# A change to a kernel

A Trainium2 kernel in raw Bass. Each change is traced through the code before it is run; then its result is given, and at the end why.

## The inputs

From the reference program:

~~~python
kernel_name = 'mk_conv_seq_d1_conv_nhwc128_r4_9134ee'
~~~

The reference program's inputs, by name, type and shape:

~~~text
x: float32 [8, 16, 128, 32]
L0_conv_g1: float32 [32]
L0_conv_b1: float32 [32]
L0_conv_qkv_w: float32 [32, 96]
L0_conv_qkv_b: float32 [96]
L0_conv_rpb: float32 [441, 4]
L0_conv_proj_w: float32 [32, 32]
L0_conv_proj_b: float32 [32]
L0_conv_g2: float32 [32]
L0_conv_b2: float32 [32]
L0_conv_fc1_w: float32 [32, 128]
L0_conv_fc1_b: float32 [128]
L0_conv_fc2_w: float32 [128, 32]
L0_conv_fc2_b: float32 [32]
~~~

## The kernel

This version passes the check below.

~~~python
from contextlib import ExitStack
import concourse.bass as bass
from concourse import mybir
B, H, W, C = 8, 16, 128, 32
HEADS, HD = 4, 8
WH, WW, SHIFT = 4, 32, 2
TOK = WH * WW
GW = W // WW
NG = H // WH
WPI = GW * NG
NWIN = B * WPI
NGRP = B * NG
F = 4 * C
HTOK = HEADS * TOK
IMG = WPI * C
SCALE = HD ** -0.5
EPS = 1e-5
NPART = 3
SLOT_PARTS = ((0, 0, 0, 1, 2, 1), (2, 1, 0, 0, 0, 1))
NSLOT = len(SLOT_PARTS[0])
KROWS = HD * NSLOT
MROWS = 2
HALF = WPI // 2 * TOK
_WIDTHS = dict(g1=1, b1=1, g2=1, b2=1, qkb=1, qks=1, fc1b=1, fc2b=1, colscale=128, wqk=256, wv=128,
               ident=128, flip=128, vb=1, wp=128, pb=C, mask=3 * 128, w1=GW * F, w2=C)
PCOL, _at = {}, 0
for _n, _w in _WIDTHS.items():
    PCOL[_n] = (_at, _at + _w)
    _at += _w
NPCOL = _at
ONES_BF16 = 1 + 0x3F80 / 2 ** 23
LEAD = 8
EXP_LAG, AV_LAG = 3, 4
HEAD_STEPS = 8
POOL_WINDOWS = (1, 5, 7, 9, 11, 13, 15)
NPROB = 8
LOOPS = 3
BODY = 2 * WPI
TAIL_STEPS = 8
def swin_kernel(nc, x, params, rel1, rel2, scratch, out):
    fp32, bf16 = mybir.dt.float32, mybir.dt.bfloat16
    ALU, ACT, AX = mybir.AluOpType, mybir.ActivationFunctionType, mybir.AxisListType
    with ExitStack() as ctx:
        def sb(name, shape, dt=fp32):
            return ctx.enter_context(nc.sbuf_tensor(name, shape, dt))
        def sem(name):
            return ctx.enter_context(nc.semaphore(name))
        X = sb("X", [128, NWIN * C])
        par = sb("par", [128, NPCOL])
        def P(name):
            a, b = PCOL[name]
            return par[:, a:b]
        rel_i = sb("rel_i", [128, 4, HTOK], bf16)
        rel_j = sb("rel_j", [128, 4, HTOK])
        ident_b = sb("ident_b", [128, 128], bf16)
        wqk_c = sb("wqk_c", [128, 256])
        wqk = sb("wqk_s", [128, 256])
        wv = sb("wv_s", [128, 128])
        w1 = sb("w1_s", [128, GW * F])
        b1wide = sb("b1wide", [128, 128])
        qk_bias = sb("qk_bias", [128, 1])
        v_bias = sb("v_bias", [128, 128])
        pb = sb("pb_full", [128, C])
        f_bias = sb("f_bias", [128, 1])
        neghalf = sb("neghalf", [128, WPI])
        q_rows = sb("q_rows", [128, 2, HEADS * WPI * TOK], bf16)
        k_rows = sb("k_rows", [128, 2, HEADS * WPI * TOK], bf16)
        parts = sb("parts", [128, 2, NPART, 2 * 512], bf16)
        rest = sb("rest", [128, 2, 512])
        ssum = sb("ssum", [128, 2, WPI])
        mean = sb("mean", [128, 2, WPI])
        vsum = sb("vsum", [128, 2, WPI])
        var = sb("var", [128, 2, WPI])
        rstd = sb("rstd", [128, 2, WPI])
        xc = sb("xc", [128, 2, IMG])
        sq = sb("sq", [128, 2, IMG])
        yn = sb("yn", [128, 2, IMG])
        yT = sb("yT", [128, 2, 512])
        va = sb("va", [128, 2, WPI * HEADS * 32])
        negm = sb("negm", [128, 2, HEADS * GW])
        m_hi = sb("m_hi", [HEADS * GW, 2, 128], bf16)
        m_mid = sb("m_mid", [HEADS * GW, 2, 128], bf16)
        prob = sb("prob", [128, NPROB, HTOK])
        oT = sb("oT", [128, 2, 512])
        rec = sb("rec", [128, GW * HEADS])
        onorm = sb("onorm", [128, 128])
        onT = sb("onT", [128, 128])
        hT = k_rows[:, 0, :].bitcast(fp32).rearrange("p (w n) -> p w n", n=512)
        mT2 = sb("mT2", [128, 512])
        res = sb("res", [128, 2, IMG])
        def bank(name):
            return ctx.enter_context(nc.psum_tensor(name, [128, 512], fp32))
        ps1 = [bank("ps1a"), bank("ps1b")]
        ps2 = [bank("ps2a"), bank("ps2b")]
        pav = bank("pav")
        pch = bank("pch")
        pst = [bank("pst0"), bank("pst1")]
        d_x0, d_x1, d_xr, d_par, d_rel = sem("d_x0"), sem("d_x1"), sem("d_xr"), sem("d_par"), sem("d_rel")
        d_scr, d_out = sem("d_scr"), [sem("d_out0"), sem("d_out1")]
        d_mrow = [sem("d_mrow0"), sem("d_mrow1")]
        d_qk = [sem("d_qk0"), sem("d_qk1")]
        w_ready, b_ps, b_ready, rel_ready, zero_ready = (sem("w_ready"), sem("b_ps"), sem("b_ready"),
                                                         sem("rel_ready"), sem("zero_ready"))
        pb_ps, pb_ready = sem("pb_ps"), sem("pb_ready")
        credits_ready, rel_ps, ident_ready = sem("credits_ready"), sem("rel_ps"), sem("ident_ready")
        sum_done, mean_done, xc_done, sq_done, var_done = (sem("sum_done"), sem("mean_done"), sem("xc_done"),
                                                           sem("sq_done"), sem("var_done"))
        veps_done, rstd_done, yn_done, xpb_done = sem("veps_done"), sem("rstd_done"), sem("yn_done"), sem("xpb_done")
        yTp_done, yT_done, qk_done, hi_done, rest_done = (sem("yTp_done"), sem("yT_done"), sem("qk_done"),
                                                          sem("hi_done"), sem("rest_done"))
        mid_done, lo_done, vp_done, va_done = sem("mid_done"), sem("lo_done"), sem("vp_done"), sem("va_done")
        s1_done, max_done = sem("s1_done"), sem("max_done")
        mT_done, mhi_done, mmid_done = sem("mT_done"), sem("mhi_done"), sem("mmid_done")
        s2_done, dve_biased = sem("s2_done"), sem("dve_biased")
        s2_copied, pool_biased = sem("s2_copied"), sem("pool_biased")
        exp_done, av_done = sem("exp_done"), sem("av_done")
        oT_done, otok_done, rec_done, on_done = sem("oT_done"), sem("otok_done"), sem("rec_done"), sem("on_done")
        onTp_done, onT_done, proj_done, x2_done = (sem("onTp_done"), sem("onT_done"), sem("proj_done"),
                                                   sem("x2_done"))
        fc1_done, gelu_done = sem("fc1_done"), sem("gelu_done")
        fc2_done, mT2_done, mlp_done, res_done = sem("fc2_done"), sem("mT2_done"), sem("mlp_done"), sem("res_done")
        CREDIT = {max_done: 2, av_done: 4, s2_done: 2 * WPI, mT_done: 2,
                  d_scr: 2 * 96, d_mrow[0]: 32, d_mrow[1]: 32, d_qk[0]: 2 * 32, d_qk[1]: 2 * 32, lo_done: 2,
                  rest_done: 2, va_done: 2, oT_done: 1, otok_done: 2, x2_done: 1, yTp_done: 2, vp_done: 2,
                  gelu_done: 4, fc2_done: 2, mT2_done: 1, res_done: 1, mlp_done: 1,
                  d_out[0]: 16, d_out[1]: 16}
        def after(eng, s, count):
            if isinstance(count, int) and count <= 0:
                return
            eng.wait_ge(s, count + CREDIT.get(s, 0))
        def after_all(eng, *waits):
            values = [c + CREDIT.get(s, 0) for s, c in waits]
            values = [v if isinstance(v, int) else eng.to_reg(v) for v in values]
            for (s, c), v in zip(waits, values):
                if not isinstance(c, int) or c > 0:
                    eng.wait_ge(s, v)
        block = ctx.enter_context(nc.Block())
        def live(it, index, n):
            return not isinstance(it, int) or 0 <= index < n
        def staged(it, j, at, n):
            b = (j - at) // WPI + 2
            return [b] if (j - at) % WPI == 0 and b >= 2 and live(it, b, n) else []
        def drive(eng, step):
            for j in range(HEAD_STEPS):
                step(0, j)
            with eng.Fori(0, LOOPS) as it:
                for j in range(HEAD_STEPS, HEAD_STEPS + BODY):
                    step(it, j)
            for j in range(HEAD_STEPS + LOOPS * BODY, NWIN + TAIL_STEPS):
                step(0, j)
        def drive_images(eng, image):
            with eng.Fori(0, 2) as it:
                image(it, 1)
                image(it, 2)
            for b in range(5, B + 1):
                image(0, b)
        def norm_cols(it, n):
            return bass.ds((it * 2 + n) % B * IMG, IMG)
        def img_cols(it, b):
            return bass.ds(it * (2 * IMG) + b * IMG, IMG)
        def win_col(jw):
            g, wx = (jw // GW) % NG, jw % GW
            return wx * NG * TOK + g * TOK
        def max_bank(k):
            return pst[(1, 1, 0, 1)[k % NG]]
        def by_pool(jw):
            return jw % WPI in POOL_WINDOWS and jw < NWIN - LEAD
        def path_count(it, jw):
            if isinstance(it, int):
                return sum(by_pool(v) == by_pool(jw) for v in range(jw + 1))
            same = [w for w in range(WPI) if (w in POOL_WINDOWS) == by_pool(jw)]
            return it * (2 * len(same)) + jw // WPI * len(same) + sum(w <= jw % WPI for w in same)
        def kind(jw):
            return 2 * ((jw // GW) % NG == NG - 1) + (jw % GW == GW - 1)
        @block.sync
        def _(sp):
            sp.dma_start(X[:, 0:IMG], x[:, 0:IMG]).then_inc(d_x0, 16)
            sp.dma_start(X[:, IMG:2 * IMG], x[:, IMG:2 * IMG]).then_inc(d_x1, 16)
            sp.dma_start(par[:, 0:PCOL["wp"][0]], params[:, 0:PCOL["wp"][0]]).then_inc(d_par, 16)
            sp.dma_start(par[:, PCOL["wp"][0]:], params[:, PCOL["wp"][0]:]).then_inc(d_par, 16)
            for t, src in enumerate((rel1, rel2)):
                for y in range(WH):
                    runs = bass.AP(src.tensor, (y * HEADS * WH) * (2 * WW - 1),
                                   [[1, WW], [2 * WW - 1, HEADS * WH], [1, WW]])
                    sp.dma_start(prob[WW * y:WW * (y + 1), t, :].rearrange("p (a c) -> p a c", c=WW),
                                 runs).then_inc(d_rel, 16)
            sp.dma_start(X[:, 2 * IMG:], x[:, 2 * IMG:]).then_inc(d_xr, 16)
            sp.wait_ge(credits_ready, 1)
            def scatter_parts(it, b):
                after_all(sp, (d_qk[0], it * 64 + 32 * (b - 1)), (d_qk[1], it * 64 + 32 * (b - 1)))
                for part, done in enumerate((hi_done, mid_done, lo_done)):
                    after(sp, done, it * 4 + 2 * (b + 1))
                    for qk in range(2):
                        rows = slice(64 * qk, 64 * qk + 64)
                        slots = [i for i, own in enumerate(SLOT_PARTS[qk]) if own == part]
                        every = slots[1] - slots[0] if len(slots) > 1 else 1
                        src = parts[rows, b % 2, part:part + 1, :].to_broadcast([64, len(slots), 2 * 512])
                        dst = scratch[b % 2, qk, :, :, slots[0]:slots[-1] + 1:every, :] \
                            .rearrange("w r s n -> (w r) s n")
                        sp.dma_start(dst, src).then_inc(d_scr, 16)
            def gather_rows(it, b):
                after_all(sp, (d_scr, it * 192 + 96 * (b + 1)),
                          (s2_done, it * 32 + 16 * (b - 1)))
                for w in range(2):
                    for qk, rows in enumerate((q_rows, k_rows)):
                        dst = rows[0:KROWS, b % 2, :].rearrange("p (h w n) -> p h w n", h=HEADS, w=2)[:, :, w, :]
                        src = scratch[b % 2, qk, w].rearrange("(h d) s n -> (d s) h n", h=HEADS)
                        sp.dma_start(dst, src).then_inc(d_qk[w], 16)
            scatter_parts(0, 0)
            sp.wait_ge(zero_ready, 3)
            gather_rows(0, 0)
            scatter_parts(0, 1)
            sp.wait_ge(zero_ready, 5)
            with sp.Fori(0, LOOPS) as it:
                for b in range(2):
                    gather_rows(it, b + 1)
                    scatter_parts(it, b + 2)
            gather_rows(0, 7)
            def store(it, b):
                after(sp, res_done, it * 2 + b + 1)
                sp.dma_start(out[:, bass.ds(it * (2 * IMG) + b * IMG, IMG)], res[:, b % 2, :]).then_inc(d_out[b], 16)
            with sp.Fori(0, B // 2) as it:
                for b in range(2):
                    store(it, b)
            for b in range(2):
                after(sp, d_out[b], 16 * (B // 2))
        @block.gpsimd
        def _(pool):
            for s, n in CREDIT.items():
                if n:
                    pool.sem_inc(s, n)
            pool.sem_inc(credits_ready, 5)
            pool.memset(neghalf[:], -0.5).then_inc(zero_ready, 1)
            pool.wait_ge(zero_ready, 1)
            def fill_rows(b):
                pool.memset(k_rows[:, b, :].bitcast(fp32), ONES_BF16).then_inc(zero_ready, 1)
                pool.memset(q_rows[:, b, :].bitcast(fp32), 0.0).then_inc(zero_ready, 1)
            fill_rows(0)
            def center(it, n):
                xs = X[:, norm_cols(it, n)].rearrange("p (w c) -> p w c", c=C)
                pool.wait_ge(mean_done, it * 2 + n + 1)
                if n >= 2:
                    pool.wait_ge(yn_done, it * 2 + n - 1)
                pool.tensor_tensor(xc[:, n % 2, :].rearrange("p (w c) -> p w c", c=C), xs,
                                   mean[:, n % 2, :].unsqueeze(2).to_broadcast([128, WPI, C]),
                                   ALU.subtract).then_inc(xc_done, 1)
            def scale(it, n):
                v = lambda t: t[:, n % 2, :].rearrange("p (w c) -> p w c", c=C)
                pool.wait_ge(veps_done, it * 2 + n + 1)
                pool.tensor_tensor(rstd[:, n % 2, :], var[:, n % 2, :], neghalf[:], ALU.pow).then_inc(rstd_done, 1)
                pool.wait_ge(rstd_done, it * 2 + n + 1)
                after(pool, yTp_done, it * 2 + n - 1)
                pool.tensor_tensor(v(yn), v(xc), rstd[:, n % 2, :].unsqueeze(2).to_broadcast([128, WPI, C]),
                                   ALU.mult).then_inc(yn_done, 1)
            def low_part(it, b, p):
                after(pool, mid_done, it * 4 + 2 * b + p + 1)
                pool.tensor_tensor(parts[:, b % 2, 2, 512 * p:512 * (p + 1)], rest[:, p, :],
                                   parts[:, b % 2, 1, 512 * p:512 * (p + 1)], ALU.subtract).then_inc(lo_done, 1)
            def add_proj_bias(it, b):
                xs = X[:, img_cols(it, b)].rearrange("p (w c) -> p w c", c=C)
                pool.tensor_tensor(xs, xs, pb[:].unsqueeze(1).to_broadcast([128, WPI, C]),
                                   ALU.add).then_inc(xpb_done, 1)
            def bias_scores(it, j):
                pool.wait_ge(s2_copied, path_count(it, j))
                pool.tensor_tensor(prob[:, j % NPROB, :], prob[:, j % NPROB, :], rel_j[:, kind(j), :],
                                   ALU.add).then_inc(pool_biased, 1)
            pool.wait_ge(d_par, 32)
            pool.wait_ge(zero_ready, 3)
            center(0, 0)
            center(0, 1)
            scale(0, 0)
            pool.wait_ge(pb_ready, 1)
            add_proj_bias(0, 0)
            scale(0, 1)
            for p in range(2):
                low_part(0, 0, p)
            pool.wait_ge(lo_done, 2 + CREDIT[lo_done])
            fill_rows(1)
            pool.wait_ge(zero_ready, 5)
            for p in range(2):
                low_part(0, 1, p)
            pool.wait_ge(d_xr, 16)
            pool.wait_ge(rel_ready, 8)
            def step(it, j):
                b, w = j // WPI, j % WPI
                if by_pool(j) and live(it, j, NWIN):
                    bias_scores(it, j)
                if w == 6 and live(it, b + 1, B):
                    add_proj_bias(it, b + 1)
                for n in staged(it, j, 0, B + 2):
                    center(it, n)
                for n in staged(it, j, 3, B + 2):
                    scale(it, n)
                for p in range(2):
                    for n in staged(it, j, 13 + p, B):
                        low_part(it, n, p)
                if j == NWIN - 2:
                    center(0, B + 2)
                if j == NWIN:
                    center(0, B + 3)
                if j == NWIN + 1:
                    scale(0, B + 2)
            drive(pool, step)
            def image(it, b):
                if live(it, b + 3, B):
                    center(it, B + b + 3)
                if live(it, b + 2, B):
                    scale(it, B + b + 2)
            drive_images(pool, image)
        @block.vector
        def _(dve):
            def means(it, n, x2_count=None):
                if x2_count is not None:
                    after(dve, x2_done, x2_count)
                dve.tensor_reduce(ssum[:, n % 2, :], X[:, norm_cols(it, n)].rearrange("p (w c) -> p w c", c=C),
                                  AX.X, ALU.add).then_inc(sum_done, 1)
                dve.wait_ge(sum_done, it * 2 + n + 1)
                dve.tensor_scalar(mean[:, n % 2, :], ssum[:, n % 2, :], 1.0 / C, None, ALU.mult).then_inc(mean_done, 1)
            def variances(it, n):
                dve.wait_ge(sq_done, it * 2 + n + 1)
                dve.tensor_reduce(vsum[:, n % 2, :], sq[:, n % 2, :].rearrange("p (w c) -> p w c", c=C), AX.X,
                                  ALU.add).then_inc(var_done, 1)
                dve.wait_ge(var_done, it * 2 + n + 1)
                dve.tensor_scalar(var[:, n % 2, :], vsum[:, n % 2, :], 1.0 / C, EPS, ALU.mult,
                                  ALU.add).then_inc(veps_done, 1)
            dve.memset(va[:], 0.0).then_inc(w_ready, 1)
            dve.wait_ge(w_ready, 1)
            dve.memset(va[:].rearrange("p a (n c) -> p (a n) c", c=32)[:, :, HD:HD + 1], 1.0).then_inc(w_ready, 1)
            dve.wait_ge(d_x0, 16)
            means(0, 0)
            dve.wait_ge(d_x1, 16)
            means(0, 1)
            dve.wait_ge(d_par, 32)
            dve.tensor_tensor(wqk_c[:].rearrange("p (a n) -> p a n", a=2), P("wqk").rearrange("p (a n) -> p a n", a=2),
                              P("colscale").unsqueeze(1).to_broadcast([128, 2, 128]), ALU.mult).then_inc(w_ready, 1)
            dve.tensor_copy(b1wide[:], P("b1").to_broadcast([128, 128])).then_inc(w_ready, 1)
            dve.tensor_scalar(wv[:], P("wv"), P("g1"), None, ALU.mult).then_inc(w_ready, 1)
            dve.wait_ge(w_ready, 5)
            dve.tensor_scalar(wqk[:], wqk_c[:], P("g1"), None, ALU.mult).then_inc(w_ready, 1)
            dve.tensor_scalar(w1[:], P("w1"), P("g2"), None, ALU.mult).then_inc(w_ready, 1)
            dve.wait_ge(b_ps, 1)
            dve.scalar_tensor_tensor(qk_bias[:], P("qkb"), P("qks"), pst[0][:, 0:1], ALU.mult,
                                     ALU.add).then_inc(b_ready, 1)
            dve.tensor_scalar(v_bias[:], pst[0][:, 128:256], P("vb"), None, ALU.add).then_inc(b_ready, 1)
            dve.tensor_tensor(f_bias[:], pst[0][:, 256:257], P("fc1b"), ALU.add).then_inc(b_ready, 1)
            dve.wait_ge(pb_ps, 1)
            dve.tensor_tensor(pb[:], pst[0][:, 0:C], P("pb"), ALU.add).then_inc(pb_ready, 1)
            def remainder(it, b, p):
                after(dve, lo_done, it * 4 + 2 * (b - 1) + p + 1)
                dve.wait_ge(hi_done, it * 4 + 2 * b + p + 1)
                dve.scalar_tensor_tensor(rest[:, p, :], pst[1 - p][:], qk_bias[:],
                                         parts[:, b % 2, 0, 512 * p:512 * (p + 1)], ALU.add,
                                         ALU.subtract).then_inc(rest_done, 1)
            def row_max(it, j):
                if j % GW == 0:
                    after(dve, mT_done, it * 8 + j // GW - 1)
                dve.wait_ge(s1_done, it * 32 + j + 1)
                dve.tensor_reduce(negm[:, (j // GW) % 2, :].rearrange("p (h w) -> p h w", h=HEADS)[:, :, j % GW],
                                  ps1[j % 2][:].rearrange("p (h n) -> p h n", h=HEADS), AX.X, ALU.max,
                                  negate=True).then_inc(max_done, 1)
            def max_parts(it, k):
                after(dve, mT_done, it * 8 + k + 1)
                after(dve, d_mrow[k % 2], it * 128 + 32 * (k // 2))
                t = max_bank(k)[0:HEADS * GW, 0:128]
                dve.tensor_copy(m_hi[:, k % 2, :], t).then_inc(mhi_done, 1)
                dve.wait_ge(mhi_done, it * 8 + k + 1)
                dve.tensor_tensor(m_mid[:, k % 2, :], t, m_hi[:, k % 2, :], ALU.subtract).then_inc(mmid_done, 1)
            variances(0, 0)
            variances(0, 1)
            for p in range(2):
                remainder(0, 0, p)
            for t, dst in enumerate((rel_i, rel_j)):
                dve.wait_ge(rel_ps, t + 1)
                dve.tensor_copy(dst[:, 0, :], ps2[t][:]).then_inc(rel_ready, 1)
                for m in range(3):
                    a = PCOL["mask"][0] + 128 * m
                    dve.tensor_tensor(dst[:, m + 1, :].rearrange("p (h n) -> p h n", h=HEADS),
                                      ps2[t][:].rearrange("p (h n) -> p h n", h=HEADS),
                                      par[:, a:a + 128].unsqueeze(1).to_broadcast([128, HEADS, 128]),
                                      ALU.add).then_inc(rel_ready, 1)
                if t == 0:
                    for p in range(2):
                        remainder(0, 1, p)
            for j in range(LEAD):
                row_max(0, j)
                if j == 4:
                    max_parts(0, 0)
            dve.wait_ge(rel_ready, 8)
            dve.wait_ge(d_xr, 16)
            def step(it, j):
                b, w, k, i = j // WPI, j % WPI, j // GW, j % GW
                for n in staged(it, j, 0, B + 2):
                    means(it, n, it * 8 + k - 2)
                if live(it, j + LEAD, NWIN):
                    row_max(it, j + LEAD)
                if i == 0 and live(it, k + 1, NGRP):
                    max_parts(it, k + 1)
                if i == 1 and live(it, k - 2, NGRP):
                    after(dve, otok_done, it * 8 + k - 1)
                    o = pch[:].rearrange("p (n c) -> p n c", c=32)
                    dve.reciprocal(rec[:].unsqueeze(2), o[:, :, HD:HD + 1]).then_inc(rec_done, 1)
                    dve.wait_ge(rec_done, it * 8 + k - 1)
                    dve.tensor_tensor(onorm[:].rearrange("p (n d) -> p n d", d=HD), o[:, :, 0:HD],
                                      rec[:].unsqueeze(2).to_broadcast([128, GW * HEADS, HD]),
                                      ALU.mult).then_inc(on_done, 1)
                if not by_pool(j) and live(it, j, NWIN):
                    dve.wait_ge(s2_done, it * 32 + j + 1 + CREDIT[s2_done])
                    after(dve, av_done, it * 32 + j - NPROB + 1)
                    dve.tensor_tensor(prob[:, j % NPROB, :], ps2[j % 2][:], rel_j[:, kind(j), :],
                                      ALU.add).then_inc(dve_biased, 1)
                for n in staged(it, j, 2, B + 2):
                    variances(it, n)
                for p in range(2):
                    for n in staged(it, j, 11 + p, B):
                        remainder(it, n, p)
                if j == NWIN - 2:
                    means(0, B + 2, 3 * NG)
                if j == NWIN:
                    variances(0, B + 2)
                    means(0, B + 3, 4 * NG)
                if i == 3 and live(it, k - 2, NGRP):
                    dve.wait_ge(proj_done, it * 8 + k - 1)
                    dve.wait_ge(xpb_done, it * 2 + (k - 2) // NG + 1)
                    xs = X[:, bass.ds(it * (2 * IMG) + (k - 2) * GW * C, GW * C)]
                    dve.tensor_tensor(xs, xs, pch[:, 0:128], ALU.add).then_inc(x2_done, 1)
            drive(dve, step)
            def mlp_out(it, b):
                after(dve, fc2_done, it * 2 + b + 1)
                after(dve, mlp_done, it * 2 + b)
                dve.tensor_scalar(mT2[:], pav[:], P("fc2b"), None, ALU.add).then_inc(mT2_done, 1)
            def add_residual(it, b):
                dve.wait_ge(mlp_done, it * 2 + b + 1 + CREDIT[mlp_done])
                after(dve, d_out[b % 2], it * 16 + 16 * (b // 2))
                dve.tensor_tensor(res[:, b % 2, :], pch[:], X[:, img_cols(it, b)], ALU.add).then_inc(res_done, 1)
            def image(it, b):
                if live(it, b + 3, B):
                    means(it, B + b + 3, it * 8 + NG * (b + 4))
                mlp_out(it, b - 1)
                if live(it, b + 2, B):
                    variances(it, B + b + 2)
                add_residual(it, b - 1)
            drive_images(dve, image)
        @block.scalar
        def _(act):
            act.wait_ge(credits_ready, 2)
            def copy_yT(it, b):
                act.wait_ge(yTp_done, it * 2 + b + 1 + CREDIT[yTp_done])
                if b < B + 2:
                    after(act, vp_done, it * 2 + b - 1)
                else:
                    act.wait_ge(fc1_done, it * 8 + 4 * (b - B - 1))
                act.activation(yT[:, b % 2, :], pst[0][:], ACT.Copy).then_inc(yT_done, 1)
            def high_part(it, b, p):
                act.wait_ge(qk_done, it * 4 + 2 * b + p + 1)
                after(act, d_scr, it * 192 + 96 * (b - 1))
                act.activation(parts[:, b % 2, 0, 512 * p:512 * (p + 1)], pst[1 - p][:], ACT.Identity,
                               bias=qk_bias[:]).then_inc(hi_done, 1)
            def middle_part(it, b, p):
                act.wait_ge(rest_done, it * 4 + 2 * b + p + 1 + CREDIT[rest_done])
                act.activation(parts[:, b % 2, 1, 512 * p:512 * (p + 1)], rest[:, p, :],
                               ACT.Copy).then_inc(mid_done, 1)
            def square(it, n):
                act.wait_ge(xc_done, it * 2 + n + 1)
                act.activation(sq[:, n % 2, :], xc[:, n % 2, :], ACT.Square).then_inc(sq_done, 1)
            def values(it, b):
                act.wait_ge(vp_done, it * 2 + b + 1 + CREDIT[vp_done])
                after(act, av_done, it * 32 + 16 * (b - 1))
                act.activation(va[:, b % 2, :].rearrange("p (n c) -> p n c", c=32)[:, :, 0:HD],
                               pst[1][:].rearrange("p (n c) -> p n c", c=HD), ACT.Copy).then_inc(va_done, 1)
            def copy_s2(it, j):
                act.wait_ge(s2_done, it * 32 + j + 1 + CREDIT[s2_done])
                after(act, av_done, it * 32 + j - NPROB + 1)
                act.activation(prob[:, j % NPROB, :], ps2[j % 2][:], ACT.Copy).then_inc(s2_copied, 1)
            def exponential(it, j):
                act.wait_ge(pool_biased if by_pool(j) else dve_biased, path_count(it, j))
                act.activation(prob[:, j % NPROB, :], prob[:, j % NPROB, :], ACT.Exp).then_inc(exp_done, 1)
            def send_max(it, k):
                act.wait_ge(mmid_done, it * 8 + k + 1)
                g = k % NG
                for r, t in enumerate((m_hi, m_mid)):
                    dst = q_rows[KROWS + r:KROWS + r + 1, (k // NG) % 2, :] \
                        .rearrange("p (a g n) -> p a g n", g=NG, n=TOK)[:, :, g, :]
                    act.dma_start(dst, t[:, k % 2, :]).then_inc(d_mrow[k % 2], 16)
            act.wait_ge(d_par, 32)
            act.activation(ident_b[:], P("ident"), ACT.Copy).then_inc(ident_ready, 1)
            square(0, 0)
            square(0, 1)
            act.wait_ge(b_ready, 3)
            for b in range(2):
                copy_yT(0, b)
                for p in range(2):
                    high_part(0, b, p)
                for p in range(2):
                    middle_part(0, b, p)
            act.wait_ge(w_ready, 2)
            values(0, 0)
            send_max(0, 0)
            def gelu(it, b, w):
                act.wait_ge(fc1_done, it * 8 + 4 * b + w + 1)
                after(act, fc2_done, it * 2 + b - 1)
                act.activation(hT[:, 4 * (b % 2) + w, :], (ps1 + ps2)[w][:], ACT.Gelu,
                               bias=f_bias[:]).then_inc(gelu_done, 1)
            def step(it, j):
                b, w, k, i = j // WPI, j % WPI, j // GW, j % GW
                for n in staged(it, j, 8, B + 2):
                    copy_yT(it, n)
                if i == 0 and live(it, k - 2, NGRP):
                    act.wait_ge(av_done, it * 32 + GW * (k - 1) + CREDIT[av_done])
                    after(act, otok_done, it * 8 + k - 3)
                    act.activation(oT[:, k % 2, :], pav[:], ACT.Copy).then_inc(oT_done, 1)
                if i == 3 and live(it, k - 2, NGRP):
                    act.wait_ge(onTp_done, it * 8 + k - 1)
                    act.activation(onT[:], pch[:, 0:128], ACT.Copy).then_inc(onT_done, 1)
                if live(it, j - EXP_LAG, NWIN):
                    exponential(it, j - EXP_LAG)
                if by_pool(j) and live(it, j, NWIN):
                    copy_s2(it, j)
                if i == 1 and live(it, k + 1, NGRP):
                    send_max(it, k + 1)
                for n in staged(it, j, 1, B + 2):
                    square(it, n)
                for p in range(2):
                    for n in staged(it, j, 10 + p, B):
                        high_part(it, n, p)
                    for n in staged(it, j, 12 + p, B):
                        middle_part(it, n, p)
                if w == 4 and live(it, b + 1, B):
                    values(it, b + 1)
                if j in (NWIN - 1, NWIN + 1):
                    square(0, B + 2 + (j > NWIN))
                if j >= NWIN + EXP_LAG and j < NWIN + EXP_LAG + GW:
                    gelu(0, 0, j - NWIN - EXP_LAG)
            drive(act, step)
            def image(it, b):
                if live(it, b, B):
                    gelu(it, b, 0)
                    gelu(it, b, 1)
                if live(it, b + 1, B):
                    copy_yT(it, B + b + 1)
                if live(it, b + 3, B):
                    square(it, B + b + 3)
                if live(it, b, B):
                    gelu(it, b, 2)
                    gelu(it, b, 3)
            drive_images(act, image)
        @block.tensor
        def _(pe):
            pe.wait_ge(credits_ready, 3)
            pe.wait_ge(w_ready, 5)
            pe.matmul(pst[0][:, 0:1], wqk_c[:, 0:128], P("b1"), start=True, stop=True)
            pe.matmul(pst[0][:, 128:256], P("wv"), b1wide[:], start=True, stop=True)
            pe.matmul(pst[0][:, 256:257], P("w1")[:, 0:128], P("b2"), start=True, stop=True).then_inc(b_ps, 1)
            def transpose_y(it, b):
                if b < B:
                    after(pe, rest_done, it * 4 + 2 * b)
                else:
                    after(pe, rest_done, 2 * B)
                    pe.wait_ge(yT_done, it * 2 + b)
                pe.wait_ge(yn_done, it * 2 + b + 1)
                for g in range(NG):
                    mm = pe.transpose(pst[0][:, 128 * g:128 * (g + 1)], yn[:, b % 2, 128 * g:128 * (g + 1)], P("ident"))
                mm.then_inc(yTp_done, 1)
            def project_qk(it, b, p, values):
                if p == 0:
                    after(pe, va_done, values)
                    after(pe, rest_done, it * 4 + 2 * b - 1)
                pe.wait_ge(yT_done, it * 2 + b + 1)
                pe.matmul(pst[1 - p][:], wqk[:, 128 * p:128 * (p + 1)], yT[:, b % 2, :], start=True,
                          stop=True).then_inc(qk_done, 1)
            def project_v(it, b, halves):
                after(pe, rest_done, halves)
                for g in range(NG):
                    mm = pe.matmul(pst[1][:, 128 * g:128 * (g + 1)], yT[:, b % 2, 128 * g:128 * (g + 1)], wv[:],
                                   start=True, stop=True)
                mm.then_inc(vp_done, 1)
            def s1(it, j):
                if (j // GW) % NG == 0 and j % 2 == 0:
                    w = (j % GW) // 2
                    after(pe, d_qk[w], it * 64 + 32 * (j // WPI + 1))
                after(pe, max_done, it * 32 + j - 1)
                c = win_col(j)
                pe.matmul(ps1[j % 2][:], ident_b[:], rel_i[:, kind(j), :], start=True, stop=False)
                for h in range(HEADS):
                    a = HALF * 2 * h + c
                    mm = pe.matmul(ps1[j % 2][:, 128 * h:128 * (h + 1)],
                                   q_rows[0:KROWS, (j // WPI) % 2, a:a + TOK],
                                   k_rows[0:KROWS, (j // WPI) % 2, a:a + TOK], start=False, stop=h == HEADS - 1)
                mm.then_inc(s1_done, 1)
            def s2(it, j):
                if j % GW == 0:
                    after(pe, d_mrow[j // GW % 2], it * 128 + 32 * (j // GW // 2 + 1))
                if j >= 2:
                    pe.wait_ge(s2_copied if by_pool(j - 2) else dve_biased, path_count(it, j - 2))
                c = win_col(j)
                for h in range(HEADS):
                    a = HALF * 2 * h + c
                    mm = pe.matmul(ps2[j % 2][:, 128 * h:128 * (h + 1)],
                                   k_rows[:, (j // WPI) % 2, a:a + TOK],
                                   q_rows[:, (j // WPI) % 2, a:a + TOK], start=True, stop=True)
                mm.then_inc(s2_done, 1)
            def av(it, j):
                k, i = j // GW, j % GW
                if i == 0:
                    after(pe, oT_done, it * 8 + k)
                    if (k % NG) == 0:
                        after(pe, va_done, it * 2 + k // NG + 1)
                after(pe, exp_done, it * 32 + j + 1)
                for h in range(HEADS):
                    a = ((j % WPI) * HEADS + h) * 32
                    mm = pe.matmul(pav[32 * h:32 * (h + 1), 128 * i:128 * (i + 1)],
                                   va[:, (j // WPI) % 2, a:a + 32], prob[:, j % NPROB, 128 * h:128 * (h + 1)],
                                   start=True, stop=True)
                mm.then_inc(av_done, 1)
            def wait_counts(s, count, total):
                pe.wait_ge(s, (min(count, total) if isinstance(count, int) else count) + CREDIT.get(s, 0))
            def transpose_max(it, k):
                b = (k - 1) // NG
                after(pe, mmid_done, it * 8 + k)
                if k % NG == 0:
                    after(pe, va_done, min(b + 2, B) if isinstance(it, int) else it * 2 + b + 2)
                    wait_counts(rest_done, it * 4 + 2 * (b + 2) + (1 if k else 2), 2 * B)
                elif k % NG == 1:
                    wait_counts(rest_done, it * 4 + 2 * (b + 1) + 1, 2 * B)
                elif k % NG == 2:
                    wait_counts(rest_done, it * 4 + 2 * (b + 1) + 2, 2 * B)
                    pe.wait_ge(yT_done, it * 2 + b + 2)
                else:
                    after(pe, va_done, min(b + 2, B) if isinstance(it, int) else it * 2 + b + 2)
                pe.wait_ge(max_done, it * 32 + GW * (k + 1) + CREDIT[max_done])
                pe.transpose(max_bank(k)[0:HEADS * GW, 0:128], negm[:, k % 2, :], P("ident")).then_inc(mT_done, 1)
            pe.wait_ge(w_ready, 6)
            pe.wait_ge(d_par, 32)
            pe.wait_ge(b_ready, 3)
            pe.matmul(pst[0][:, 0:C], v_bias[:], P("wp")[:, 0:C], start=True, stop=True).then_inc(pb_ps, 1)
            pe.wait_ge(d_rel, 8 * 16)
            for t in range(2):
                pe.matmul(ps2[t][:], P("flip"), prob[:, t, :], start=True, stop=True).then_inc(rel_ps, 1)
            pe.wait_ge(pb_ready, 1)
            for b in range(2):
                transpose_y(0, b)
                for p in range(2):
                    project_qk(0, b, p, 0)
            project_v(0, 0, 4)
            pe.wait_ge(rel_ready, 4)
            pe.wait_ge(ident_ready, 1)
            for j in range(LEAD):
                s1(0, j)
                if j == 5:
                    transpose_max(0, 0)
            def fc1(it, b, w):
                if w == 0:
                    pe.wait_ge(yT_done, it * 2 + B + b + 1)
                if isinstance(it, int) and b == 0:
                    if w < 2:
                        after(pe, max_done, NWIN)
                    else:
                        pe.wait_ge(s2_copied if by_pool(NWIN - 4 + w) else dve_biased, path_count(0, NWIN - 4 + w))
                after(pe, gelu_done, it * 8 + 4 * (b - 1) + w + 1)
                pe.matmul((ps1 + ps2)[w][:], w1[:, F * w:F * (w + 1)], yT[:, b % 2, :], start=True,
                          stop=True).then_inc(fc1_done, 1)
            def step(it, j):
                b, w, k, i = j // WPI, j % WPI, j // GW, j % GW
                if live(it, j + LEAD, NWIN):
                    s1(it, j + LEAD)
                if w == 4 and live(it, b + 1, B):
                    pe.wait_ge(mmid_done, it * 8 + k + 1)
                    project_v(it, b + 1, it * 4 + 2 * b + 4)
                if i == 0 and live(it, k + 1, NGRP):
                    transpose_max(it, k + 1)
                if live(it, j, NWIN):
                    s2(it, j)
                if live(it, j - AV_LAG, NWIN):
                    av(it, j - AV_LAG)
                for n in staged(it, j, 7, B + 2):
                    pe.wait_ge(mmid_done, it * 8 + k + 2)
                    transpose_y(it, n)
                for p in range(2):
                    for n in staged(it, j, 9 + p, B):
                        pe.wait_ge(mmid_done, it * 8 + k + 2)
                        project_qk(it, n, p, it * 2 + n)
                if i == 0 and live(it, k - 2, NGRP):
                    after(pe, oT_done, it * 8 + k - 1)
                    after(pe, x2_done, it * 8 + k - 2)
                    for u in range(GW):
                        mm = pe.transpose(pch[:, 128 * u:128 * (u + 1)], oT[:, k % 2, 128 * u:128 * (u + 1)],
                                          P("ident"))
                    mm.then_inc(otok_done, 1)
                if i == 2 and live(it, k - 2, NGRP):
                    pe.wait_ge(on_done, it * 8 + k - 1)
                    pe.transpose(pch[:, 0:128], onorm[:], P("ident")).then_inc(onTp_done, 1)
                if i == 3 and live(it, k - 2, NGRP):
                    pe.wait_ge(onT_done, it * 8 + k - 1)
                    pe.matmul(pch[:, 0:128], onT[:], P("wp"), start=True, stop=True).then_inc(proj_done, 1)
                if j in (NWIN - 2, NWIN - 1):
                    fc1(0, 0, j - NWIN + 2)
                if j in (NWIN + 1, NWIN + 2):
                    fc1(0, 0, j - NWIN + 1)
            drive(pe, step)
            after(pe, x2_done, NGRP)
            def fc2(it, b):
                after(pe, gelu_done, it * 8 + 4 * (b + 1))
                after(pe, mT2_done, it * 2 + b)
                for w in range(GW):
                    mm = pe.matmul(pav[32 * w:32 * (w + 1), :], P("w2"), hT[:, 4 * (b % 2) + w, :], start=True,
                                   stop=True)
                mm.then_inc(fc2_done, 1)
            def transpose_out(it, b):
                after(pe, mT2_done, it * 2 + b + 1)
                after(pe, res_done, it * 2 + b)
                for g in range(NG):
                    mm = pe.transpose(pch[:, 128 * g:128 * (g + 1)], mT2[:, 128 * g:128 * (g + 1)], P("ident"))
                mm.then_inc(mlp_done, 1)
            def image(it, b):
                if live(it, b, B):
                    fc1(it, b, 0)
                    fc1(it, b, 1)
                fc2(it, b - 1)
                if live(it, b + 1, B):
                    transpose_y(it, B + b + 1)
                if live(it, b, B):
                    fc1(it, b, 2)
                transpose_out(it, b - 1)
                if live(it, b, B):
                    fc1(it, b, 3)
            drive_images(pe, image)
def _to_tokens(x):
    import numpy as np
    x = np.roll(x, (-SHIFT, -SHIFT), axis=(1, 2))
    x = x.reshape(B, NG, WH, GW, WW, C).transpose(2, 4, 0, 1, 3, 5)
    return np.ascontiguousarray(x.reshape(TOK, NWIN * C))
def _from_tokens(y):
    import numpy as np
    y = y.reshape(WH, WW, B, NG, GW, C).transpose(2, 3, 0, 4, 1, 5).reshape(B, H, W, C)
    return np.ascontiguousarray(np.roll(y, (SHIFT, SHIFT), axis=(1, 2)))
def _masks():
    import numpy as np
    y, x = np.divmod(np.arange(TOK), WW)
    below, right = (y >= WH - SHIFT).astype(int), (x >= WW - SHIFT).astype(int)
    return [np.where(r[:, None] != r[None, :], -100.0, 0.0).astype(np.float32)
            for r in (right, below, 2 * below + right)]
def _pack(p):
    import numpy as np
    a = np.zeros((128, NPCOL), np.float32)
    def put(name, v):
        lo, hi = PCOL[name]
        a[:, lo:hi] = v
    for n, k in (("g1", "g1"), ("b1", "b1"), ("g2", "g2"), ("b2", "b2"), ("fc2b", "fc2_b")):
        put(n, np.tile(p[k], GW)[:, None])
    put("fc1b", p["fc1_b"][:, None])
    put("qkb", np.concatenate([np.tile(p["qkv_b"][C * qk:C * (qk + 1)], 2) for qk in range(2)])[:, None])
    scale = np.repeat([SCALE, 1.0], 2 * C).astype(np.float32)
    put("qks", scale[:, None])
    put("colscale", scale[None, :])
    put("vb", np.tile(p["qkv_b"][2 * C:], GW)[:, None])
    put("pb", p["proj_b"][None, :])
    put("ident", np.eye(128, dtype=np.float32))
    put("flip", np.kron(np.eye(WH, dtype=np.float32), np.eye(WW, dtype=np.float32)[::-1]))
    put("mask", np.concatenate(_masks(), 1))
    put("w2", p["fc2_w"])
    wqk, wv, wp = (a[:, PCOL[n][0]:PCOL[n][1]] for n in ("wqk", "wv", "wp"))
    w1 = a[:, PCOL["w1"][0]:PCOL["w1"][1]]
    for w in range(GW):
        rows = slice(C * w, C * (w + 1))
        half, half_w = w % 2, w // 2
        for qk in range(2):
            at = 128 * half + 64 * qk + C * half_w
            wqk[rows, at:at + C] = p["qkv_w"][:, C * qk:C * (qk + 1)]
        wv[rows, C * w:C * (w + 1)] = p["qkv_w"][:, 2 * C:]
        wp[rows, C * w:C * (w + 1)] = p["proj_w"]
        w1[rows, F * w:F * (w + 1)] = p["fc1_w"]
    return a
def _runs(rpb):
    import numpy as np
    t = rpb.T.reshape(HEADS, 2 * WH - 1, 2 * WW - 1)
    return [np.ascontiguousarray(np.stack([s[:, WH - 1 - y:2 * WH - 1 - y, :] for y in range(WH)]))
            for s in (t[:, ::-1, ::-1], t)]
def kernel(**inputs):
    import numpy as np
    import concourse.bacc as bacc
    from concourse.bass_utils import run_bass_kernel_spmd
    p = {k.removeprefix("L0_conv_"): np.asarray(v) for k, v in inputs.items()}
    rel_i, rel_j = _runs(p["rpb"])
    arrays = {"x_tok": _to_tokens(p["x"]), "params": _pack(p), "rel_i_runs": rel_i, "rel_j_runs": rel_j}
    nc = bacc.Bacc("TRN2", target_bir_lowering=False, num_devices=1)
    ins = [nc.dram_tensor(k, v.shape, mybir.dt.float32, kind="ExternalInput").ap() for k, v in arrays.items()]
    scratch = nc.dram_tensor("slots", (2, 2, 2, C, NSLOT, HALF), mybir.dt.bfloat16, kind="Internal").ap()
    out = nc.dram_tensor("y_tok", (TOK, NWIN * C), mybir.dt.float32, kind="ExternalOutput").ap()
    swin_kernel(nc, *ins, scratch, out)
    r = run_bass_kernel_spmd(nc, [arrays], core_ids=[0])
    return _from_tokens(r.results[0]["y_tok"])
~~~

## The check

Each version is built for the chip and then run in the instruction-level simulator with its race detector on. The run must end, and the outputs must be finite and agree with the reference within bounds. A version can fail by a data race, a semaphore race, a deadlock, NaN or inf, wrong values, a read of memory that it has not written, or a refusal by the build. The simulator fills memory that was never written with NaN and refuses most reads of bytes that still belong to an earlier tile.

## Change 1, to the kernel above

~~~diff
--- before.py
+++ after.py
@@ -101,7 +101,7 @@
         d_qk = [sem("d_qk0"), sem("d_qk1")]
         w_ready, b_ps, b_ready, rel_ready, zero_ready = (sem("w_ready"), sem("b_ps"), sem("b_ready"),
                                                          sem("rel_ready"), sem("zero_ready"))
-        pb_ps, pb_ready = sem("pb_ps"), sem("pb_ready")
+        pb_ps, pb_ready, q0_zero = sem("pb_ps"), sem("pb_ready"), sem("q0_zero")
         credits_ready, rel_ps, ident_ready = sem("credits_ready"), sem("rel_ps"), sem("ident_ready")
         sum_done, mean_done, xc_done, sq_done, var_done = (sem("sum_done"), sem("mean_done"), sem("xc_done"),
                                                            sem("sq_done"), sem("var_done"))
@@ -207,10 +207,10 @@
                         src = scratch[b % 2, qk, w].rearrange("(h d) s n -> (d s) h n", h=HEADS)
                         sp.dma_start(dst, src).then_inc(d_qk[w], 16)
             scatter_parts(0, 0)
-            sp.wait_ge(zero_ready, 3)
+            sp.wait_ge(q0_zero, 1)
             gather_rows(0, 0)
             scatter_parts(0, 1)
-            sp.wait_ge(zero_ready, 5)
+            sp.wait_ge(zero_ready, 4)
             with sp.Fori(0, LOOPS) as it:
                 for b in range(2):
                     gather_rows(it, b + 1)
@@ -234,7 +234,8 @@
             pool.wait_ge(zero_ready, 1)
             def fill_rows(b):
                 pool.memset(k_rows[:, b, :].bitcast(fp32), ONES_BF16).then_inc(zero_ready, 1)
-                pool.memset(q_rows[:, b, :].bitcast(fp32), 0.0).then_inc(zero_ready, 1)
+                if b:
+                    pool.memset(q_rows[:, b, :].bitcast(fp32), 0.0).then_inc(zero_ready, 1)
             fill_rows(0)
             def center(it, n):
                 xs = X[:, norm_cols(it, n)].rearrange("p (w c) -> p w c", c=C)
@@ -265,7 +266,7 @@
                 pool.tensor_tensor(prob[:, j % NPROB, :], prob[:, j % NPROB, :], rel_j[:, kind(j), :],
                                    ALU.add).then_inc(pool_biased, 1)
             pool.wait_ge(d_par, 32)
-            pool.wait_ge(zero_ready, 3)
+            pool.wait_ge(zero_ready, 2)
             center(0, 0)
             center(0, 1)
             scale(0, 0)
@@ -276,7 +277,7 @@
                 low_part(0, 0, p)
             pool.wait_ge(lo_done, 2 + CREDIT[lo_done])
             fill_rows(1)
-            pool.wait_ge(zero_ready, 5)
+            pool.wait_ge(zero_ready, 4)
             for p in range(2):
                 low_part(0, 1, p)
             pool.wait_ge(d_xr, 16)
@@ -312,12 +313,14 @@
             def means(it, n, x2_count=None):
                 if x2_count is not None:
                     after(dve, x2_done, x2_count)
+                after(dve, xc_done, it * 2 + n - 1)
                 dve.tensor_reduce(ssum[:, n % 2, :], X[:, norm_cols(it, n)].rearrange("p (w c) -> p w c", c=C),
                                   AX.X, ALU.add).then_inc(sum_done, 1)
                 dve.wait_ge(sum_done, it * 2 + n + 1)
                 dve.tensor_scalar(mean[:, n % 2, :], ssum[:, n % 2, :], 1.0 / C, None, ALU.mult).then_inc(mean_done, 1)
             def variances(it, n):
                 dve.wait_ge(sq_done, it * 2 + n + 1)
+                after(dve, rstd_done, it * 2 + n - 1)
                 dve.tensor_reduce(vsum[:, n % 2, :], sq[:, n % 2, :].rearrange("p (w c) -> p w c", c=C), AX.X,
                                   ALU.add).then_inc(var_done, 1)
                 dve.wait_ge(var_done, it * 2 + n + 1)
@@ -395,14 +398,6 @@
                     row_max(it, j + LEAD)
                 if i == 0 and live(it, k + 1, NGRP):
                     max_parts(it, k + 1)
-                if i == 1 and live(it, k - 2, NGRP):
-                    after(dve, otok_done, it * 8 + k - 1)
-                    o = pch[:].rearrange("p (n c) -> p n c", c=32)
-                    dve.reciprocal(rec[:].unsqueeze(2), o[:, :, HD:HD + 1]).then_inc(rec_done, 1)
-                    dve.wait_ge(rec_done, it * 8 + k - 1)
-                    dve.tensor_tensor(onorm[:].rearrange("p (n d) -> p n d", d=HD), o[:, :, 0:HD],
-                                      rec[:].unsqueeze(2).to_broadcast([128, GW * HEADS, HD]),
-                                      ALU.mult).then_inc(on_done, 1)
                 if not by_pool(j) and live(it, j, NWIN):
                     dve.wait_ge(s2_done, it * 32 + j + 1 + CREDIT[s2_done])
                     after(dve, av_done, it * 32 + j - NPROB + 1)
@@ -418,6 +413,14 @@
                 if j == NWIN:
                     variances(0, B + 2)
                     means(0, B + 3, 4 * NG)
+                if i == 1 and live(it, k - 2, NGRP):
+                    after(dve, otok_done, it * 8 + k - 1)
+                    o = pch[:].rearrange("p (n c) -> p n c", c=32)
+                    dve.reciprocal(rec[:].unsqueeze(2), o[:, :, HD:HD + 1]).then_inc(rec_done, 1)
+                    dve.wait_ge(rec_done, it * 8 + k - 1)
+                    dve.tensor_tensor(onorm[:].rearrange("p (n d) -> p n d", d=HD), o[:, :, 0:HD],
+                                      rec[:].unsqueeze(2).to_broadcast([128, GW * HEADS, HD]),
+                                      ALU.mult).then_inc(on_done, 1)
                 if i == 3 and live(it, k - 2, NGRP):
                     dve.wait_ge(proj_done, it * 8 + k - 1)
                     dve.wait_ge(xpb_done, it * 2 + (k - 2) // NG + 1)
@@ -461,6 +464,7 @@
                                ACT.Copy).then_inc(mid_done, 1)
             def square(it, n):
                 act.wait_ge(xc_done, it * 2 + n + 1)
+                after(act, var_done, it * 2 + n - 1)
                 act.activation(sq[:, n % 2, :], xc[:, n % 2, :], ACT.Square).then_inc(sq_done, 1)
             def values(it, b):
                 act.wait_ge(vp_done, it * 2 + b + 1 + CREDIT[vp_done])
@@ -485,6 +489,9 @@
             act.activation(ident_b[:], P("ident"), ACT.Copy).then_inc(ident_ready, 1)
             square(0, 0)
             square(0, 1)
+            act.wait_ge(zero_ready, 2)
+            act.activation(q_rows[:, 0, :].bitcast(fp32), k_rows[:, 0, :].bitcast(fp32), ACT.Copy,
+                           scale=0.0).then_inc(q0_zero, 1)
             act.wait_ge(b_ready, 3)
             for b in range(2):
                 copy_yT(0, b)
@@ -528,20 +535,18 @@
                     values(it, b + 1)
                 if j in (NWIN - 1, NWIN + 1):
                     square(0, B + 2 + (j > NWIN))
-                if j >= NWIN + EXP_LAG and j < NWIN + EXP_LAG + GW:
-                    gelu(0, 0, j - NWIN - EXP_LAG)
+                for u in range(2):
+                    if NWIN + EXP_LAG <= j < NWIN + EXP_LAG + GW:
+                        unit = 2 * (j - NWIN - EXP_LAG) + u
+                        gelu(0, unit // GW, unit % GW)
             drive(act, step)
             def image(it, b):
-                if live(it, b, B):
-                    gelu(it, b, 0)
-                    gelu(it, b, 1)
                 if live(it, b + 1, B):
                     copy_yT(it, B + b + 1)
-                if live(it, b + 3, B):
-                    square(it, B + b + 3)
-                if live(it, b, B):
-                    gelu(it, b, 2)
-                    gelu(it, b, 3)
+                    for w in range(GW):
+                        gelu(it, b + 1, w)
+                        if w == 1 and live(it, b + 3, B):
+                            square(it, B + b + 3)
             drive_images(act, image)
         @block.tensor
         def _(pe):
@@ -678,7 +683,7 @@
                     for n in staged(it, j, 9 + p, B):
                         pe.wait_ge(mmid_done, it * 8 + k + 2)
                         project_qk(it, n, p, it * 2 + n)
-                if i == 0 and live(it, k - 2, NGRP):
+                if i == 1 and live(it, k - 2, NGRP):
                     after(pe, oT_done, it * 8 + k - 1)
                     after(pe, x2_done, it * 8 + k - 2)
                     for u in range(GW):
@@ -693,8 +698,10 @@
                     pe.matmul(pch[:, 0:128], onT[:], P("wp"), start=True, stop=True).then_inc(proj_done, 1)
                 if j in (NWIN - 2, NWIN - 1):
                     fc1(0, 0, j - NWIN + 2)
-                if j in (NWIN + 1, NWIN + 2):
-                    fc1(0, 0, j - NWIN + 1)
+                if j in (NWIN, NWIN + 1):
+                    fc1(0, 0, j - NWIN + 2)
+                if NWIN + 4 <= j < NWIN + 4 + GW:
+                    fc1(0, 1, j - NWIN - 4)
             drive(pe, step)
             after(pe, x2_done, NGRP)
             def fc2(it, b):
@@ -711,17 +718,17 @@
                     mm = pe.transpose(pch[:, 128 * g:128 * (g + 1)], mT2[:, 128 * g:128 * (g + 1)], P("ident"))
                 mm.then_inc(mlp_done, 1)
             def image(it, b):
-                if live(it, b, B):
-                    fc1(it, b, 0)
-                    fc1(it, b, 1)
+                ahead = live(it, b + 1, B)
+                if ahead:
+                    transpose_y(it, B + b + 1)
                 fc2(it, b - 1)
-                if live(it, b + 1, B):
-                    transpose_y(it, B + b + 1)
-                if live(it, b, B):
-                    fc1(it, b, 2)
+                if ahead:
+                    fc1(it, b + 1, 0)
+                    fc1(it, b + 1, 1)
                 transpose_out(it, b - 1)
-                if live(it, b, B):
-                    fc1(it, b, 3)
+                if ahead:
+                    fc1(it, b + 1, 2)
+                    fc1(it, b + 1, 3)
             drive_images(pe, image)
 def _to_tokens(x):
     import numpy as np
~~~

### Trace

1. The hunks, in order.
 - New semaphore `q0_zero`.
 - SP waits `q0_zero` 1 before `gather_rows(0, 0)`, then `zero_ready` 4.
 - `fill_rows(0)` no longer zeroes `q_rows[:, 0, :]`; Pool's waits become `zero_ready` 2 and 4.
 - `means`, `variances` and `square` gain waits on `xc_done`, `rstd_done` and `var_done`.
 - VectorE's reciprocal/`onorm` block moves after the bias add in the same step.
 - ScalarE zeroes `q_rows[:, 0]` through a scaled Copy of `k_rows[:, 0]`.
 - Gelu of images 0 and 1 runs in the tail; ScalarE's `image` does `b + 1`.
 - PE's `oT` transposes into `pch` move from `i == 0` to `i == 1`.
 - `fc1` of images 0 and 1 goes into the tail; PE's `image` runs `fc1(it, b + 1, ..)`.

2. `zero_ready` now counts neghalf 1, k buffer 0 2, k buffer 1 3, q buffer 1 4. All come from Pool and 4 is the total, so waiting for 4 means all fills. ScalarE waits 2, so neghalf and k buffer 0 have landed. Pool's own wait of 2 covers neghalf, used by `pow`.

3. Is the new Copy legal and truly zero? Both operands are SBUF fp32 views of [128, 4096], and an ACTIVATE takes an immediate scale. The source is `ONES_BF16`, a finite number near 1, written in every partition, so the product is 0 and never NaN. The gather that overwrites `k_rows[0:KROWS, 0]` waits `q0_zero`, after the read; that also implies k's memset. Rows `KROWS` up get `send_max(0, 0)`, behind `mmid_done`, hence row max, `s1`, `d_qk` and the gather. `s2` reads all 128 rows only after that `d_mrow`. Buffer 1 is gathered after `zero_ready` 4. Nothing reaches `q_rows` unfilled.

4. Could the ScalarE wait jam startup? Pool reaches the k memset after only credits and neghalf. ScalarE has already issued `square(0, 1)`, fed by `center`, which does not need `q0_zero`. The queue moves.

5. New norm waits: `means(n)` wants `xc_done >= n - 1`, which is `center(n - 2)`, the reader of `mean[n % 2]`. n = 0, 1 return at once; in the loop n = 3, 4 with `it * 2` matches two centers per trip. None of the three semaphores is in `CREDIT`. `means(11)` at step 128 needs 10, `center(9)` from step 112. `means(12)` needs `center(10)`, Pool step 126. `variances(11)` needs `rstd_done` 10, `scale(9)`. `square(12)` in image 1 needs `var_done` 11, `variances(10)` at step 128. `square(13)` in image 2 needs `variances(11)`, VectorE image 1 after `mlp_out(0)`, which needs only gelu of image 0 and `fc2(0)`. Each target lies earlier; each semaphore has one in-order producer.

6. Does moving `otok` cross the new VectorE order? At j = 4k + 1 PE does `s1`, `s2(j)`, `av(j - 4)`, possibly `project_qk`, then waits `oT_done`, `x2_done` and transposes. VectorE does row max of j + 8, bias of j where the window is not a Pool one (at these steps only 121 and 125), then waits `otok_done`. Bias j needs `s2(j)`, ahead of the transpose, so no circle. Left in its old place, the reciprocal would at 121 and 125 have preceded a bias that PE does not need until `s2(j + 2)`. At w = 9 `project_qk` waits `yT_done`, made by ScalarE at w = 8, and `mmid_done` k + 2, made by VectorE at `i == 0`.

7. Data around `pch`: for group k - 2 the transpose waits `x2_done` k - 2 plus credit 1, so the previous read is over. `onTp` follows `on_done`, after both reads of `o`. ScalarE refills `oT[k % 2]` after `otok_done` k - 3, the transpose made in step k - 2. The last group, k = 33, has its steps at j = 133, 134 and 135, inside `TAIL_STEPS`.

8. Tail by hand. PE: `fc1(0,0,0..3)` at 126 to 129, `fc1(0,1,0..3)` at 132 to 135. ScalarE: units 0,1 at 132; 2,3 at 133; 4,5 at 134; 6,7 at 135, so image 0 then image 1.
 `fc1(0,0,2)` at 128 waits bias 126 and w = 3 waits bias 127; both are VectorE steps past, and neither window is a Pool one since they lie beyond `NWIN - LEAD`.
 `fc1(0,1,0)` at 132 waits `yT_done` 10, from `copy_yT(9)` at 120, and `gelu_done` 1 + 4, from ScalarE 132. That step first copies `oT`, needing `av(127)` of PE 131.
 PE 133 transposes with `oT_done` from ScalarE 132, then waits gelu 2.
 ScalarE 135 copies `onT` (from PE 134) before its gelus; PE 135 projects after `onT_done`, then emits `fc1(0,1,3)`, which the last gelu needs. All of this resolves.

9. Is `hT` free at step 132? It is `k_rows[:, 0]`, 4096 fp32 or 8 slots of 512; images 0 and 1 take slots 0 to 3 and 4 to 7. Image 6 is its last attention user, windows 96 to 111. Gelu waits `fc1_done`, and the Trainium skill's TensorE page says matmuls complete in program order, so those reads are over. Gelu of image 2 waits `fc2_done` 1 plus credit 2 before reusing slots 0 to 3.

10. Image phase, b = 1: PE does `transpose_y(10)` (needs `yn_done` 11, Pool step 129), `fc2(0)`, then `fc1(2, 0)` needing `yT_done` 11 and gelu 5. ScalarE's `copy_yT(10)` waits `fc1_done` 4, so `yT[0]` was read by image 0. Gelu 2,0 and 2,1 follow, then `square(12)`. `transpose_out(0)` waits VectorE `mlp_out(0)`, which follows `means(12)`. Then `fc1(2, 2..3)`.
 b = 2: `transpose_y(11)` needs `scale(11)`, Pool image 1, which needs `variances(11)`, VectorE image 1 before its `add_residual(0)`. Good. `copy_yT(11)` waits `fc1_done` 8, image 1 done with `yT[1]`.
 b = 6: `transpose_y(15)`, `fc1(7, ..)`, gelu 7; b = 7, 8 only `fc2` and the output transpose. Images 2 to 7 are each made once.

11. PSUM in that phase: each `fc1` waits the gelu that read the same bank, w by w; `fc2` writes `pav` after `oT_done` 32 and then `mT2_done`; `transpose_out` writes `pch` after all `x2_done`, then `res_done`. No bank has two open engines.

12. Weighing: every buffer rewritten earlier has a counted wait, and no cycle turned up in start, tail or image loops. The riskiest new access is the ScalarE write of `q_rows[:, 0]` under the gather DMA, closed by `sp.wait_ge(q0_zero, 1)`; next is early `fc1(0,1,w)` over ps banks, closed by `after(pe, gelu_done, ..)`. The forecast is a pass.

Verdict before the run: it passes the check (chance of passing: 90 in 100).

### Result

The version deadlocked.

~~~text
DeadlockException: Deadlock detected!
simulate(): machine quiescent with 15 timeline(s) still parked — deadlock:
  Core 0: PE waits for ACT, ACT waits for PE.
  The program has branches, so an instruction said to be still to come may never run.
  Core 0: PE is stuck at I-3801 (Matmult, kernel.py:698): onT_done (Sem157) is 31 and must be >= 32. ACT I-2052 (Activation, kernel.py:520) would add 1, but comes 1 instruction after I-2050, where ACT is stuck.
  Core 0: ACT is stuck at I-2050 (Activation, kernel.py:508): fc1_done (Sem160) is 7 and must be >= 8. PE I-3803 (Matmult, kernel.py:664) would add 1, but comes 1 instruction after I-3801, where PE is stuck; 16 more instructions would add to it.
  Core 0: PL is stuck at I-449 (RegisterAlu, just before kernel.py:245): mean_done (Sem124) is 12 and must be >= 13. DVE I-1329 (TensorScalarPtr, kernel.py:320) would add 1, but comes 9 instructions after I-1298, where DVE is stuck; 1 more instruction would add to it.
  Core 0: SP is stuck at I-4003 (FusedRegOps, just before kernel.py:221): res_done (Sem165) is 1 and must be >= 2. DVE I-1352 (TensorTensor, kernel.py:437) would add 1, but comes 19 instructions after I-1
~~~

## Trying a fix

ACT is stuck in `gelu` with `fc1_done` 7 of 8; PE is stuck before its last projection with `onT_done` 31 of 32. Trace step 8 reads ScalarE's start as 132, but `EXP_LAG` is 3, so the Gelu pairs run in steps 131 to 134. Unit 7, `gelu(0, 1, 3)`, falls in 134 and needs `fc1(0, 1, 3)`, which PE emits in 135 after the projection. That projection waits for the `onT` copy, which ScalarE makes in 135. The change's `NWIN + 4` range on PE sets this off. The eighth `fc1` must precede the last projection, or the last Gelu must follow the last `onT` copy. Starting `fc1(0, 1, ..)` at `NWIN + EXP_LAG` ties both ranges together and leaves the first Gelus in place. The printed message is cut in its SP line.

~~~diff
--- before.py
+++ after.py
@@ -701,6 +701,6 @@
                 if j in (NWIN, NWIN + 1):
                     fc1(0, 0, j - NWIN + 2)
-                if NWIN + 4 <= j < NWIN + 4 + GW:
-                    fc1(0, 1, j - NWIN - 4)
+                if NWIN + EXP_LAG <= j < NWIN + EXP_LAG + GW:
+                    fc1(0, 1, j - NWIN - EXP_LAG)
             drive(pe, step)
             after(pe, x2_done, NGRP)
~~~

PE now emits `fc1(0, 1, 0..3)` in 131 to 134, after gelus 1 to 4 from ScalarE 131 and 132. Units 4 to 7 in 133 and 134 then find all eight products, and the `onT` copy in 135 releases the projection. `av(127)` still precedes the new `fc1` in 131, so the `oT` copy of 132 is fed. Counts and bank waits stay the same. The remaining risk is the image phase, which had barely started; its counts close by hand. Chance of passing: 90 in 100.

The patched version passed the check.

The run confirms that the tail no longer locks and that the image phase, which the deadlocked run had barely entered, ends with right values; the patched version was not run on a chip. The patch cures the fault. It adds no wait and keeps every part of the change, moving only PE's `fc1(0, 1, ..)` one step earlier. Starting ScalarE's Gelu range at `NWIN + 4` would be another place to mend, not run here.

## Why change 1 failed

The rule comes from the code. Each engine meets its waits in its own instruction order, so PE and ScalarE must not each wait for something that the other issues later.

Before the change the tail ran only image 0's Gelu. Its `fc1` were issued at 126, 127, 129 and 130, all before PE's last projection.

A chip would hang too. The Trainium skill's page on debugging hangs lists unsatisfiable semaphore waits as a cause.

The trace in hindsight. Step 8 went wrong. It wrote "ScalarE: units 0,1 at 132; 2,3 at 133; 4,5 at 134; 6,7 at 135", which takes `EXP_LAG` as 4. The printed line is `EXP_LAG, AV_LAG = 3, 4`.

Its sentence "ScalarE 135 copies `onT` (from PE 134) before its gelus" is therefore false: no tail Gelu runs at 135. That sentence hid the cycle. The claim that `fc1(0,1,0)` waits for a Gelu of ScalarE 132, behind the `oT` copy, is false too, since unit 0 runs at 131. Step 9's "step 132" has the same slip.

The PE side, `fc1(0,1,0..3)` at 132 to 135, was right for the failing version. "All of this resolves" in step 8 is false, and step 12's "no cycle turned up" is false for the tail, resting on the wrong number.

To carry over. When a change schedules a producer and a consumer on two engines by step number, one with a named lag and the other with a literal, put in the printed value of the lag. Then compare the place of each unit on both queues, the last included, with the other waits those two engines share.
